# A change to a kernel

A Trainium2 kernel in raw Bass. Each change is traced through the code before it is run; then its result is given, and at the end why.

## The inputs

From the reference program:

~~~python
kernel_name = 'mk_conv_seq_d1_conv_nhwc96_fe286c'
_drawn_inputs = setup_inputs
def setup_inputs(seed: int = 0):
    np.random.seed(seed)
    _w = jnp.asarray
    def _rec_inputs():
        import jax
        import jax.numpy as jnp
        _gk = jax.random.key(seed)
        x = -9.26e-05 + 0.9999 * jax.random.normal(jax.random.fold_in(_gk, 1), (8, 512, 96, 96), jnp.float32)
        return x
    x = _rec_inputs()
    def _L0_conv_setup():
        import jax, jax.numpy as jnp
        import numpy as np
        B, C, H, W = (8, 512, 96, 96)
        CQ = C // 8
        NEG = jnp.float32(1e+30)
        ks = jax.random.split(jax.random.key(seed), 8)
        s = 0.05
        return {'x': jax.random.normal(ks[0], (B, C, H, W), jnp.float32), 'Wq': jax.random.normal(ks[1], (CQ, C), jnp.float32) * s, 'bq': jnp.zeros((CQ,), jnp.float32), 'Wk': jax.random.normal(ks[2], (CQ, C), jnp.float32) * s, 'bk': jnp.zeros((CQ,), jnp.float32), 'Wv': jax.random.normal(ks[3], (C, C), jnp.float32) * s, 'bv': jnp.zeros((C,), jnp.float32), 'gamma': jnp.full((1,), 0.1, jnp.float32)}
    _L0_conv_all = _L0_conv_setup()
    _L0_conv_in = {k: v for k, v in _L0_conv_all.items() if k in ('Wq', 'bq', 'Wk', 'bk', 'Wv', 'bv', 'gamma', )}
    del _L0_conv_all
    return {
        "x": x,
        "L0_conv_Wq": _L0_conv_in["Wq"],
        "L0_conv_bq": _L0_conv_in["bq"],
        "L0_conv_Wk": _L0_conv_in["Wk"],
        "L0_conv_bk": _L0_conv_in["bk"],
        "L0_conv_Wv": _L0_conv_in["Wv"],
        "L0_conv_bv": _L0_conv_in["bv"],
        "L0_conv_gamma": _L0_conv_in["gamma"],
    }
def setup_inputs(seed=0):
    import zlib
    import numpy as np
    out = dict(_drawn_inputs(seed))
    spreads = {'L0_conv_bq': (0.0, 0.321), 'L0_conv_bk': (0.0, 0.8), 'L0_conv_bv': (0.0, 0.8)}
    factors = {}
    for name, (base, spread) in spreads.items():
        noise = np.random.default_rng([zlib.crc32(name.encode()), seed]).standard_normal(out[name].shape)
        drawn = base * np.exp(spread * noise) if base else spread * noise
        out[name] = jnp.asarray(drawn.astype(out[name].dtype))
    for name, factor in factors.items():
        out[name] = (out[name] * factor).astype(out[name].dtype)
    return out
~~~

## The kernel

This version passes the check below.

~~~python
from contextlib import ExitStack
import concourse.bass as bass
from concourse import mybir
ALU = mybir.AluOpType
ACT = mybir.ActivationFunctionType
AX_X = mybir.AxisListType.X
F32 = mybir.dt.float32
F32R = mybir.dt.float32r
P = 128
N = 96
POS = N * N
ROWS = 4
CP = ROWS * N
CHUNKS = N // ROWS
ERING = 4
PRING = 3
PIECE = 2
PIECES = N // PIECE
CRING = 6
RRING = 3
CBANKS = 4
RBANKS = 3
A_FIRST, A_LAST = 6, 17
B_FIRST, B_LAST = 18, 22
B_EACH = 5
def a_chunks(n):
    return [2 * (n - A_FIRST), 2 * (n - A_FIRST) + 1] if A_FIRST <= n <= A_LAST else []
def b_groups(n):
    first = (n - B_FIRST) * B_EACH
    return list(range(first, min(first + B_EACH, CHUNKS))) if B_FIRST <= n <= B_LAST else []
def out_slot(n):
    return n % (CHUNKS - 1)
def criss_cross_attention(nc, x, x_col, x_row, wqk_t, wv_t, bqk, bv, gamma, out):
    B = x.shape[0]
    C = wv_t.shape[0]
    CT = C // P
    CQ = wqk_t.shape[1] // 2
    assert x.shape[1] == CHUNKS and x.shape[2] == P and x.shape[3] == CT * CP and 2 * CQ == P
    HALVES = 2
    halves = [slice(h * CT // HALVES, (h + 1) * CT // HALVES) for h in range(HALVES)]
    SLOT = CT * CP
    e_dram = nc.dram_tensor("e_scratch", (2, B, N, N, N), F32, kind="Internal").ap()
    ctx = ExitStack()
    with ctx:
        def sb(name, shape, dt=F32, at=None):
            return (at or ctx).enter_context(nc.sbuf_tensor(name, shape, dt))
        def sem(name):
            return ctx.enter_context(nc.semaphore(name))
        with ExitStack() as s1:
            XA = sb("XA", [P, 2, CT, CP], F32, s1)
            Sx = sb("Sx", [P, 2, CT, CP], F32R, s1)
            E = sb("E", [P, ERING, ROWS, N], F32, s1)
            KQ = sb("KQ", [P, POS], F32, s1)
            Kg = sb("Kg", [P, 2, CP], F32, s1)
            st = sb("st", [P, 4, N], F32, s1)
        with ExitStack() as s2:
            sb("below_raw", [P, 16, CT, CP], F32, s2)
            raw_v = sb("raw_v", [P, CT, C], F32, s2)
            raw_qk = sb("raw_qk", [P, CT, P], F32, s2)
        Y = sb("Y", [P, CHUNKS + 1, CT, CP])
        SX_SLOTS, E_SLOT, KQ_SLOT, KG_SLOT = (2, 3), 4, 5, 11
        Wv_hi = sb("Wv_hi", [P, CT, C], F32R)
        Wv_lo = sb("Wv_lo", [P, CT, C], F32R)
        Wqk_hi = sb("Wqk_hi", [P, CT, P], F32R)
        Wqk_lo = sb("Wqk_lo", [P, CT, P], F32R)
        XT_r = sb("XT_r", [P, RRING, PIECE, C])
        with ExitStack() as s3:
            XT_c = sb("XT_c", [P, CRING - RRING, PIECE, C], F32, s3)
        Sy = sb("Sy", [P, 2, CT, CP], F32R)
        Pe = sb("Pe", [N, PRING, ROWS, N])
        Pt = sb("Pt", [P, 2, CP])
        Q = sb("Q", [P, 2, CP])
        mx = sb("mx", [N, 2, N])
        zs = sb("zs", [N, 2, N])
        F = sb("F", [N, 2, N])
        ident = sb("ident", [N, N])
        bqk_sb = sb("bqk_sb", [P, 1])
        gamma_sb = sb("gamma_sb", [P, 1])
        bv_sb = sb("bv_sb", [P, CT])
        bank = [ctx.enter_context(nc.psum_tensor(f"bank{i}", [P, 512], F32)) for i in range(8)]
        oc_ps, or_ps, proj_ps = (*bank[0:3], bank[5]), bank[0:RBANKS], bank[3:5]
        ec_ps, t_ps = bank[5:7], bank[7]
        st_ps, f_ps = bank[5], bank[6]
        def qk_ps(a, m):
            return bank[3] if a == 0 and m % 2 else bank[5]
        def er_ps(a, m):
            return bank[4] if a == 0 and m % 2 else bank[6]
        def turns(a):
            return 2 if a == 0 else 1
        def column_piece(i):
            j = i % CRING
            return XT_r[:, j, :, :] if j < RRING else XT_c[:, j - RRING, :, :]
        wqk_in, wv_in, small_in = sem("wqk_in"), sem("wv_in"), sem("small_in")
        w_hi_made, w_lo_made, gbv_made = sem("w_hi_made"), sem("w_lo_made"), sem("gbv_made")
        ident_made, zeros_made = sem("ident_made"), sem("zeros_made")
        xt_zeroed, kg_zeroed = sem("xt_zeroed"), sem("kg_zeroed")
        xa_in = [sem(f"xa_in{j}") for j in range(2)]
        x_hi_made, x_lo_made, x_half_used = sem("x_hi_made"), sem("x_lo_made"), sem("x_half_used")
        qk_summed, kq_evicted = sem("qk_summed"), sem("kq_evicted")
        q_gathered, k_gathered = sem("q_gathered"), sem("k_gathered")
        e_summed, e_maxed, e_shifted = sem("e_summed"), sem("e_maxed"), sem("e_shifted")
        e_exped, c_masked, z_summed = sem("e_exped"), sem("c_masked"), sem("z_summed")
        e_stored = [sem(f"e_stored{j}") for j in range(ERING)]
        st_turned, st_step, st_exped = sem("st_turned"), sem("st_step"), sem("st_exped")
        f_turned, f_made = sem("f_turned"), sem("f_made")
        p_in = [sem(f"p_in{j}") for j in range(PRING)]
        p_scaled, p_turned, pt_made = sem("p_scaled"), sem("p_turned"), sem("pt_made")
        xtc_in = [sem(f"xtc_in{j}") for j in range(CRING)]
        xtr_in = [sem(f"xtr_in{j}") for j in range(RRING)]
        o_summed = sem("o_summed")
        c_moved_dve, c_moved_act, r_added = sem("c_moved_dve"), sem("c_moved_act"), sem("r_added")
        y_hi_made, y_lo_made = sem("y_hi_made"), sem("y_lo_made")
        proj_summed, out_made = sem("proj_summed"), sem("out_made")
        xres_in = [sem(f"xres_in{j}") for j in range(2)]
        out_stored = [sem(f"out_stored{j}") for j in range(2)]
        by_dma = (*xa_in, *e_stored, *p_in, *xtc_in, *xtr_in, *xres_in, *out_stored)
        by_pe = (x_half_used, qk_summed, e_summed, p_turned, o_summed, proj_summed)
        by_act = (x_hi_made, kq_evicted, q_gathered, e_exped, pt_made, c_moved_act, y_hi_made)
        by_dve = (x_lo_made, e_maxed, e_shifted, z_summed, c_moved_dve, r_added, y_lo_made, out_made, f_made)
        by_pool = (k_gathered, c_masked, p_scaled)
        START = {**{s: 16 for s in by_dma}, **{s: 8 for s in (*by_pe, *by_act, *by_dve, *by_pool)}}
        def past(s, n):
            return n + START[s]
        def e_no(a, i):
            return a * (2 * CHUNKS) + i + 1
        def p_no(b, i):
            return b * (2 * CHUNKS) + i + 1
        def o_no(b, i):
            return b * (2 * N) + i + 1
        def out_landed(eng, b, n):
            eng.wait_ge(out_stored[n % 2], past(out_stored[n % 2], 16 * (b * (CHUNKS // 2) + n // 2 + 1)))
        def e_landed(eng, a, i):
            eng.wait_ge(e_stored[i % ERING], past(e_stored[i % ERING], 16 * (a * (2 * CHUNKS // ERING) + i // ERING + 1)))
        def batches(eng, prologue, whole, last):
            prologue()
            for b in range(B - 1):
                whole(b)
            last(B - 1)
        block = ctx.enter_context(nc.Block())
        @block.sync
        def _(sp):
            for s in by_dma:
                sp.sem_inc(s, START[s])
            def load_xa(a, m, before=True):
                j = m % 2
                if m >= 2:
                    sp.wait_ge(x_lo_made, past(x_lo_made, (a * CHUNKS + m - 1) * HALVES))
                elif before:
                    out_landed(sp, a - 1, m)
                sp.dma_start(XA[:, j, :, :].rearrange("p t n -> p (t n)"), x[a, m, :, :]).then_inc(xa_in[j], 16)
            def store_row_energies(a, m):
                sp.wait_ge(e_exped, past(e_exped, e_no(a, m)))
                sp.dma_start(e_dram[1, a, :, m * ROWS:(m + 1) * ROWS, :], E[0:N, m % ERING, :, :])\
                    .then_inc(e_stored[m % ERING], 16)
            def store_column_energies(a, g):
                sp.wait_ge(c_masked, past(c_masked, a * CHUNKS + g + 1))
                sp.dma_start(e_dram[0, a, :, g * ROWS:(g + 1) * ROWS, :], E[0:N, g % ERING, :, :])\
                    .then_inc(e_stored[g % ERING], 16)
            def load_p(b, i):
                along, n = i // CHUNKS, i % CHUNKS
                sp.wait_ge(p_turned, past(p_turned, p_no(b, i - PRING)))
                e_landed(sp, b, n if along else CHUNKS + n)
                sp.dma_start(Pe[:, i % PRING, :, :], e_dram[along, b, :, n * ROWS:(n + 1) * ROWS, :])\
                    .then_inc(p_in[i % PRING], 16)
            def load_xtc(b, i):
                if i < RRING:
                    sp.wait_ge(o_summed, past(o_summed, o_no(b, -1)))
                elif i < CRING:
                    sp.wait_ge(proj_summed, past(proj_summed, b * (CHUNKS * CT)))
                else:
                    sp.wait_ge(o_summed, past(o_summed, o_no(b, (i - CRING) * PIECE + PIECE - 1)))
                sp.dma_start(column_piece(i)[0:N, :, :], x_col[b, :, i * PIECE:(i + 1) * PIECE, :])\
                    .then_inc(xtc_in[i % CRING], 16)
            def load_xtr(b, i):
                if i < RRING:
                    sp.wait_ge(o_summed, past(o_summed, o_no(b, (PIECES - CRING + i) * PIECE + PIECE - 1)))
                else:
                    sp.wait_ge(o_summed, past(o_summed, o_no(b, N + (i - RRING) * PIECE + PIECE - 1)))
                sp.dma_start(XT_r[0:N, i % RRING, :, :], x_row[b, :, i * PIECE:(i + 1) * PIECE, :])\
                    .then_inc(xtr_in[i % RRING], 16)
            def load_xres(b, n):
                if n in (0, CHUNKS - 1):
                    sp.wait_ge(x_lo_made, past(x_lo_made, min(b + (1 if n == 0 else 2), B) * CHUNKS * HALVES))
                    out_landed(sp, b - 1 if n == 0 else b, CHUNKS - 1 if n == 0 else 0)
                else:
                    sp.wait_ge(y_lo_made, past(y_lo_made, (b * CHUNKS + n) * HALVES))
                sp.dma_start(Y[:, out_slot(n), :, :].rearrange("p t n -> p (t n)"), x[b, n, :, :])\
                    .then_inc(xres_in[n % 2], 16)
            def store_out(b, n):
                sp.wait_ge(out_made, past(out_made, (b * CHUNKS + n + 1) * CT))
                sp.dma_start(out[b, n, :, :], Y[:, out_slot(n), :, :].rearrange("p t n -> p (t n)"))\
                    .then_inc(out_stored[n % 2], 16)
            def first_loads(b):
                for i in range(RRING):
                    load_xtc(b, i)
                for i in range(PRING):
                    load_p(b, i)
            def column_stage(b):
                for i in range(RRING, CRING):
                    load_xtc(b, i)
                load_xres(b, 0)
                for g in range(CHUNKS):
                    load_p(b, g + PRING)
                    for i in (2 * g + CRING, 2 * g + CRING + 1):
                        if i < PIECES:
                            load_xtc(b, i)
                        elif i < PIECES + RRING:
                            load_xtr(b, i - PIECES)
            def row_stage(b, more):
                load_p(b, CHUNKS + 3)
                load_xtr(b, 3)
                load_xtr(b, 4)
                load_p(b, CHUNKS + 4)
                load_xtr(b, 5)
                for n in range(CHUNKS):
                    a_now = a_chunks(n) if more else []
                    b_now = b_groups(n) if more else []
                    if n + 1 < CHUNKS:
                        load_xres(b, n + 1)
                    if more and n + 1 == A_FIRST:
                        load_xa(b + 1, 0)
                        load_xa(b + 1, 1)
                    if a_now and a_now[0]:
                        store_row_energies(b + 1, a_now[0] - 1)
                    if a_now and a_now[0] + 2 < CHUNKS:
                        load_xa(b + 1, a_now[0] + 2)
                    if 2 * n + 6 < PIECES:
                        load_xtr(b, 2 * n + 6)
                    if n + 5 < CHUNKS:
                        load_p(b, CHUNKS + n + 5)
                    if more and n == CHUNKS - 2:
                        first_loads(b + 1)
                    if a_now:
                        store_row_energies(b + 1, a_now[0])
                        if a_now[1] + 2 < CHUNKS:
                            load_xa(b + 1, a_now[1] + 2)
                    if b_now and b_now[0] == 0:
                        store_row_energies(b + 1, CHUNKS - 1)
                    for g in b_now[:3]:
                        store_column_energies(b + 1, g)
                    store_out(b, n)
                    if 2 * n + 7 < PIECES:
                        load_xtr(b, 2 * n + 7)
                    for g in b_now[3:]:
                        store_column_energies(b + 1, g)
            def prologue():
                sp.dma_start(raw_qk[:, :, :], wqk_t.rearrange("(t p) n -> p t n", p=P)).then_inc(wqk_in, 16)
                load_xa(0, 0, before=False)
                sp.dma_start(bqk_sb[:, :], bqk).then_inc(small_in, 16)
                sp.dma_start(gamma_sb[:, :], gamma.to_broadcast((P, 1))).then_inc(small_in, 16)
                sp.dma_start(bv_sb[:, :], bv).then_inc(small_in, 16)
                load_xa(0, 1, before=False)
                sp.dma_start(raw_v[:, :, :], wv_t.rearrange("(t p) n -> p t n", p=P)).then_inc(wv_in, 16)
                for m in range(CHUNKS):
                    if m + 2 < CHUNKS:
                        load_xa(0, m + 2)
                    if m:
                        store_row_energies(0, m - 1)
                store_row_energies(0, CHUNKS - 1)
                for g in range(CHUNKS):
                    store_column_energies(0, g)
                    if g == CHUNKS // 2:
                        first_loads(0)
            def whole(b):
                column_stage(b)
                row_stage(b, True)
            def last(b):
                column_stage(b)
                row_stage(b, False)
            batches(sp, prologue, whole, last)
            for j in range(2):
                sp.wait_ge(out_stored[j], past(out_stored[j], 16 * (CHUNKS // 2) * B))
        @block.gpsimd
        def _(pool):
            for s in by_pool:
                pool.sem_inc(s, START[s])
            def gather_k(a, g):
                if g == 0:
                    pool.wait_ge(kq_evicted, past(kq_evicted, (a + 1) * CHUNKS))
                    pool.wait_ge(kg_zeroed, a + 1)
                pool.wait_ge(e_summed, past(e_summed, e_no(a, CHUNKS + g - 2)))
                src = KQ[0:CQ, :].rearrange("p (h w) -> p w h", w=N)[:, g * ROWS:(g + 1) * ROWS, :]
                nc.gpsimd.tensor_copy(Kg[0:CQ, g % 2, :].rearrange("p (w h) -> p w h", w=ROWS), src)\
                    .then_inc(k_gathered, 1)
            def zero_kg(a, before=True):
                if before:
                    out_landed(pool, a - 1, KG_SLOT)
                    pool.wait_ge(p_scaled, past(p_scaled, p_no(a - 1, CHUNKS + B_FIRST + 3)))
                nc.gpsimd.memset(Kg[CQ:P, :, :], 0.0).then_inc(kg_zeroed, 1)
                pool.wait_ge(kg_zeroed, a + 1)
            def mask(a, g):
                pool.wait_ge(e_exped, past(e_exped, e_no(a, CHUNKS + g)))
                at = E[0:N, g % ERING, :, :]
                nc.gpsimd.affine_select(out=at, in_=at, compare_op=ALU.not_equal, fill=0.0, base=0,
                                        pattern=[[0, ROWS], [-1, N]], channel_multiplier=1).then_inc(c_masked, 1)
            def scale(b, i):
                along, n = i // CHUNKS, i % CHUNKS
                if n == 0:
                    pool.wait_ge(f_made, past(f_made, b * 2 + along + 1))
                pool.wait_ge(p_in[i % PRING], past(p_in[i % PRING], 16 * (b * (2 * CHUNKS // PRING) + i // PRING + 1)))
                f = F[:, along, n * ROWS:(n + 1) * ROWS].unsqueeze(2).to_broadcast((N, ROWS, N))
                nc.gpsimd.tensor_tensor(Pe[:, i % PRING, :, :], Pe[:, i % PRING, :, :], f, ALU.mult)\
                    .then_inc(p_scaled, 1)
            def zero_xt(b):
                pool.wait_ge(proj_summed, past(proj_summed, b * (CHUNKS * CT)))
                nc.gpsimd.memset(XT_c[N:P, :, :, :], 0.0).then_inc(xt_zeroed, 1)
            def column_stage(b):
                for i in range(PRING):
                    scale(b, i)
                zero_xt(b)
                for g in range(CHUNKS):
                    scale(b, g + PRING)
            def row_stage(b, more):
                scale(b, CHUNKS + 3)
                for n in range(CHUNKS):
                    b_now = b_groups(n) if more else []
                    if b_now and b_now[0] == 0:
                        zero_kg(b + 1)
                        gather_k(b + 1, 0)
                        gather_k(b + 1, 1)
                    for g in b_now[:3]:
                        if g + 2 < CHUNKS:
                            gather_k(b + 1, g + 2)
                        mask(b + 1, g)
                    if n + 4 < CHUNKS:
                        scale(b, CHUNKS + n + 4)
                    for g in b_now[3:]:
                        if g + 2 < CHUNKS:
                            gather_k(b + 1, g + 2)
                        mask(b + 1, g)
            def prologue():
                nc.gpsimd.memset(ident[:, :], 0.0).then_inc(ident_made, 1)
                pool.wait_ge(ident_made, 1)
                nc.gpsimd.affine_select(out=ident[:, :], in_=ident[:, :], compare_op=ALU.not_equal, fill=1.0,
                                        base=0, pattern=[[-1, N]], channel_multiplier=1).then_inc(ident_made, 1)
                pool.wait_ge(ident_made, 2)
                nc.gpsimd.memset(Q[CQ:P, :, :], 0.0).then_inc(zeros_made, 1)
                pool.wait_ge(zeros_made, 1)
                nc.gpsimd.memset(Pt[N:P, :, :], 0.0).then_inc(zeros_made, 1)
                nc.gpsimd.memset(XT_r[N:P, :, :, :], 0.0).then_inc(zeros_made, 1)
                pool.wait_ge(zeros_made, 3)
                zero_kg(0, before=False)
                gather_k(0, 0)
                gather_k(0, 1)
                for g in range(CHUNKS):
                    if g + 2 < CHUNKS:
                        gather_k(0, g + 2)
                    mask(0, g)
            def whole(b):
                column_stage(b)
                row_stage(b, True)
            def last(b):
                column_stage(b)
                row_stage(b, False)
            batches(pool, prologue, whole, last)
        @block.scalar
        def _(act):
            for s in by_act:
                act.sem_inc(s, START[s])
            def round_x(a, m, before=True):
                j = m % 2
                act.wait_ge(xa_in[j], past(xa_in[j], 16 * (a * (CHUNKS // 2) + m // 2 + 1)))
                if m == 0 and before:
                    for slot in SX_SLOTS:
                        out_landed(act, a - 1, slot)
                for h, cts in enumerate(halves):
                    if h == 0:
                        act.wait_ge(x_half_used, past(x_half_used, a * CHUNKS + m))
                    else:
                        act.wait_ge(qk_summed, past(qk_summed, a * CHUNKS + m))
                    nc.scalar.activation(Sx[:, 0, cts, :], XA[:, j, cts, :], ACT.Copy).then_inc(x_hi_made, 1)
            def evict_kq(a, m, before=True):
                ps = qk_ps(a, m)
                act.wait_ge(qk_summed, past(qk_summed, a * CHUNKS + m + 1))
                act.wait_ge(e_summed, past(e_summed, e_no(a, m - 2)))
                if m % 4 == 0 and before:
                    out_landed(act, a - 1, KQ_SLOT + m // 4)
                nc.scalar.activation(KQ[:, m * CP:(m + 1) * CP], ps[:, 0:CP], ACT.Identity, bias=bqk_sb[:, :])
                nc.scalar.activation(Q[0:CQ, m % 2, :], ps[CQ:P, 0:CP], ACT.Identity, bias=bqk_sb[CQ:P, :])\
                    .then_inc(kq_evicted, 1)
            def exponentials(a, i):
                act.wait_ge(e_shifted, past(e_shifted, e_no(a, i)))
                at = E[0:N, i % ERING, :, :]
                nc.scalar.activation(at, at, ACT.Exp).then_inc(e_exped, 1)
            def gather_q(a, g):
                if g == 0:
                    act.wait_ge(kq_evicted, past(kq_evicted, (a + 1) * CHUNKS))
                act.wait_ge(e_summed, past(e_summed, e_no(a, CHUNKS + g - 2)))
                src = KQ[CQ:P, :].rearrange("p (h w) -> p w h", w=N)[:, g * ROWS:(g + 1) * ROWS, :]
                nc.scalar.activation(Q[0:CQ, g % 2, :].rearrange("p (w h) -> p w h", w=ROWS), src, ACT.Copy)\
                    .then_inc(q_gathered, 1)
            def copy_turned(b, i):
                act.wait_ge(p_turned, past(p_turned, p_no(b, i)))
                act.wait_ge(o_summed, past(o_summed, o_no(b, (i - 2) * ROWS + ROWS - 1)))
                nc.scalar.activation(Pt[0:N, i % 2, :], t_ps[0:N, 0:CP], ACT.Copy).then_inc(pt_made, 1)
            def move_column(b, i):
                act.wait_ge(o_summed, past(o_summed, o_no(b, i)))
                to = Y[:, 1:, :, :].rearrange("p n t (r w) -> p t n r w", w=N)[:, :, :, :, i]
                for t in range(CT):
                    last = nc.scalar.activation(
                        to[:, t, :, :], oc_ps[i % CBANKS][:, t * N:(t + 1) * N].rearrange("p (n r) -> p n r", r=ROWS),
                        ACT.Copy)
                last.then_inc(c_moved_act, 1)
            def round_y(b, n):
                act.wait_ge(r_added, past(r_added, b * N + (n + 1) * ROWS))
                act.wait_ge(proj_summed, past(proj_summed, (b * CHUNKS + n) * CT))
                if n == 0:
                    act.wait_ge(o_summed, past(o_summed, o_no(b, N - 1)))
                for cts in halves:
                    nc.scalar.activation(Sy[:, 0, cts, :], Y[:, n + 1, cts, :], ACT.Copy).then_inc(y_hi_made, 1)
            def factors(a):
                act.wait_ge(st_step, a * 8 + 3)
                nc.scalar.activation(st[0:N, 1:3, :], st[0:N, 1:3, :], ACT.Exp).then_inc(st_exped, 1)
            def column_stage(b):
                copy_turned(b, 0)
                for j in range(2):
                    out_landed(act, b - 1, CHUNKS - 3 + j)
                act.wait_ge(y_lo_made, past(y_lo_made, b * CHUNKS * HALVES))
                for i in range(ERING):
                    e_landed(act, b, 2 * CHUNKS - ERING + i)
                act.wait_ge(f_made, past(f_made, b * 2 + 2))
                for g in range(CHUNKS):
                    copy_turned(b, g + 1)
                    move_column(b, g * ROWS + 1)
                    move_column(b, g * ROWS + 3)
            def row_stage(b, more):
                copy_turned(b, CHUNKS + 1)
                round_y(b, 0)
                copy_turned(b, CHUNKS + 2)
                for n in range(CHUNKS):
                    a_now = a_chunks(n) if more else []
                    b_now = b_groups(n) if more else []
                    if a_now:
                        evict_kq(b + 1, a_now[0])
                        round_x(b + 1, a_now[1])
                        exponentials(b + 1, a_now[0])
                        evict_kq(b + 1, a_now[1])
                    if more and n + 1 == A_FIRST:
                        round_x(b + 1, 0)
                    if a_now and a_now[1] + 1 < CHUNKS:
                        round_x(b + 1, a_now[1] + 1)
                    if b_now and b_now[0] == 0:
                        gather_q(b + 1, 0)
                        gather_q(b + 1, 1)
                    for g in b_now[:3]:
                        if g + 2 < CHUNKS:
                            gather_q(b + 1, g + 2)
                        exponentials(b + 1, CHUNKS + g)
                    if n + 1 < CHUNKS:
                        round_y(b, n + 1)
                    if n + 3 < CHUNKS:
                        copy_turned(b, CHUNKS + n + 3)
                    if a_now:
                        exponentials(b + 1, a_now[1])
                    for g in b_now[3:]:
                        if g + 2 < CHUNKS:
                            gather_q(b + 1, g + 2)
                        exponentials(b + 1, CHUNKS + g)
                if more:
                    factors(b + 1)
            def prologue():
                act.wait_ge(wqk_in, 16)
                nc.scalar.activation(Wqk_hi[:, :, :], raw_qk[:, :, :], ACT.Copy).then_inc(w_hi_made, 1)
                round_x(0, 0, before=False)
                act.wait_ge(small_in, 48)
                for m in range(CHUNKS):
                    if m + 1 < CHUNKS:
                        round_x(0, m + 1)
                    evict_kq(0, m, before=False)
                    if m:
                        exponentials(0, m - 1)
                exponentials(0, CHUNKS - 1)
                gather_q(0, 0)
                gather_q(0, 1)
                for g in range(CHUNKS):
                    if g + 2 < CHUNKS:
                        gather_q(0, g + 2)
                    exponentials(0, CHUNKS + g)
                factors(0)
            def whole(b):
                column_stage(b)
                row_stage(b, True)
            def last(b):
                column_stage(b)
                row_stage(b, False)
            batches(act, prologue, whole, last)
        @block.vector
        def _(dve):
            for s in by_dve:
                dve.sem_inc(s, START[s])
            def low_x(a, m):
                for h, cts in enumerate(halves):
                    dve.wait_ge(x_hi_made, past(x_hi_made, (a * CHUNKS + m) * HALVES + h + 1))
                    nc.vector.tensor_tensor(Sx[:, 1, cts, :], XA[:, m % 2, cts, :], Sx[:, 0, cts, :].bitcast(F32),
                                            ALU.subtract).then_inc(x_lo_made, 1)
            def low_y(b, n, h):
                dve.wait_ge(y_hi_made, past(y_hi_made, (b * CHUNKS + n) * HALVES + h + 1))
                nc.vector.tensor_tensor(Sy[:, 1, halves[h], :], Y[:, n + 1, halves[h], :],
                                        Sy[:, 0, halves[h], :].bitcast(F32), ALU.subtract).then_inc(y_lo_made, 1)
            def shift(a, i, before=True):
                along, n = 1 - i // CHUNKS, i % CHUNKS
                src = er_ps(a, n) if along else ec_ps[n % 2]
                ps = src[0:N, 0:CP].rearrange("p (r n) -> p r n", r=ROWS)
                m = mx[:, along, n * ROWS:(n + 1) * ROWS]
                dve.wait_ge(e_summed, past(e_summed, e_no(a, i)))
                nc.vector.tensor_reduce(m, ps, AX_X, ALU.max).then_inc(e_maxed, 1)
                if i == 0 and before:
                    out_landed(dve, a - 1, E_SLOT)
                e_landed(dve, a, i - ERING)
                dve.wait_ge(e_maxed, past(e_maxed, e_no(a, i)))
                nc.vector.tensor_tensor(E[0:N, i % ERING, :, :], ps, m.unsqueeze(2).to_broadcast((N, ROWS, N)),
                                        ALU.subtract).then_inc(e_shifted, 1)
            def sum_z(a, i):
                along, n = 1 - i // CHUNKS, i % CHUNKS
                if along:
                    dve.wait_ge(e_exped, past(e_exped, e_no(a, i)))
                else:
                    dve.wait_ge(c_masked, past(c_masked, a * CHUNKS + n + 1))
                nc.vector.tensor_reduce(zs[:, along, n * ROWS:(n + 1) * ROWS], E[0:N, i % ERING, :, :], AX_X, ALU.add)\
                    .then_inc(z_summed, 1)
            def factors(a, before=True):
                turned = st_ps[0:N, 0:2 * N].rearrange("p (k n) -> p k n", k=2)
                dve.wait_ge(st_turned, a + 1)
                if before:
                    out_landed(dve, a - 1, KG_SLOT)
                nc.vector.tensor_tensor(st[0:N, 0, :], turned[:, 0, :], mx[:, 0, :], ALU.max).then_inc(st_step, 1)
                dve.wait_ge(st_step, a * 8 + 1)
                nc.vector.tensor_tensor(st[0:N, 1, :], mx[:, 0, :], st[0:N, 0, :], ALU.subtract).then_inc(st_step, 1)
                nc.vector.tensor_tensor(st[0:N, 2, :], turned[:, 0, :], st[0:N, 0, :], ALU.subtract)\
                    .then_inc(st_step, 1)
            def factors_of_columns(a):
                turned = st_ps[0:N, 0:2 * N].rearrange("p (k n) -> p k n", k=2)
                steps = a * 8
                dve.wait_ge(z_summed, past(z_summed, e_no(a, 2 * CHUNKS - 1)))
                dve.wait_ge(st_exped, a + 1)
                nc.vector.tensor_tensor(st[0:N, 3, :], turned[:, 1, :], st[0:N, 2, :], ALU.mult).then_inc(st_step, 1)
                nc.vector.tensor_tensor(st[0:N, 0, :], st[0:N, 1, :], zs[:, 0, :], ALU.mult).then_inc(st_step, 1)
                dve.wait_ge(st_step, steps + 5)
                nc.vector.tensor_tensor(st[0:N, 0, :], st[0:N, 0, :], st[0:N, 3, :], ALU.add).then_inc(st_step, 1)
                nc.vector.tensor_scalar(st[0:N, 1:3, :], st[0:N, 1:3, :], gamma_sb[0:N, 0:1], None, ALU.mult)\
                    .then_inc(st_step, 1)
                dve.wait_ge(st_step, steps + 7)
                nc.vector.reciprocal(st[0:N, 3, :], st[0:N, 0, :]).then_inc(st_step, 1)
                dve.wait_ge(st_step, steps + 8)
                dve.wait_ge(p_scaled, past(p_scaled, p_no(a, -1)))
                nc.vector.tensor_tensor(F[:, 0, :], st[0:N, 1, :], st[0:N, 3, :], ALU.mult).then_inc(f_made, 1)
                nc.vector.tensor_tensor(st[0:N, 0, :], st[0:N, 2, :], st[0:N, 3, :], ALU.mult).then_inc(f_turned, 1)
            def factors_of_rows(a):
                dve.wait_ge(f_turned, a * 2 + 2)
                nc.vector.tensor_copy(F[:, 1, :], f_ps[0:N, 0:N]).then_inc(f_made, 1)
            def move_column(b, i):
                dve.wait_ge(o_summed, past(o_summed, o_no(b, i)))
                to = Y[:, 1:, :, :].rearrange("p n t (r w) -> p t n r w", w=N)[:, :, :, :, i]
                for t in range(CT):
                    last = nc.vector.tensor_copy(
                        to[:, t, :, :], oc_ps[i % CBANKS][:, t * N:(t + 1) * N].rearrange("p (n r) -> p n r", r=ROWS))
                last.then_inc(c_moved_dve, 1)
            def add_row(b, n, r):
                i = n * ROWS + r
                dve.wait_ge(o_summed, past(o_summed, o_no(b, N + i)))
                at = Y[:, n + 1, :, r * N:(r + 1) * N]
                nc.vector.tensor_tensor(at, or_ps[i % RBANKS][:, 0:CT * N].rearrange("p (t n) -> p t n", t=CT), at,
                                        ALU.add).then_inc(r_added, 1)
            def finish(b, n, c):
                dve.wait_ge(proj_summed, past(proj_summed, (b * CHUNKS + n) * CT + c + 1))
                if c == 0:
                    j = n % 2
                    dve.wait_ge(xres_in[j], past(xres_in[j], 16 * (b * (CHUNKS // 2) + n // 2 + 1)))
                at = Y[:, out_slot(n), c, :]
                nc.vector.scalar_tensor_tensor(at, proj_ps[c % 2][:, 0:CP], bv_sb[:, c:c + 1], at,
                                               op0=ALU.add, op1=ALU.add).then_inc(out_made, 1)
            def column_stage(b):
                for j in range(2):
                    out_landed(dve, b - 1, CHUNKS - 3 + j)
                for i in range(ERING):
                    e_landed(dve, b, 2 * CHUNKS - ERING + i)
                for g in range(CHUNKS):
                    move_column(b, g * ROWS)
                    move_column(b, g * ROWS + 2)
            def row_stage(b, more):
                dve.wait_ge(c_moved_act, past(c_moved_act, (b + 1) * (N // 2)))
                for r in range(ROWS):
                    add_row(b, 0, r)
                add_row(b, 1, 0)
                low_y(b, 0, 0)
                add_row(b, 1, 1)
                low_y(b, 0, 1)
                add_row(b, 1, 2)
                add_row(b, 1, 3)
                for n in range(CHUNKS):
                    a_now = a_chunks(n) if more else []
                    b_now = b_groups(n) if more else []
                    turn_now = more and n == CHUNKS - 1
                    finish(b, n, 0)
                    if b_now and b_now[0]:
                        sum_z(b + 1, CHUNKS + b_now[0] - 1)
                    if a_now:
                        low_x(b + 1, a_now[1])
                        shift(b + 1, a_now[0])
                    if b_now:
                        shift(b + 1, CHUNKS + b_now[0])
                    if turn_now:
                        sum_z(b + 1, 2 * CHUNKS - 1)
                        factors(b + 1)
                    finish(b, n, 1)
                    if b_now:
                        shift(b + 1, CHUNKS + b_now[1])
                        sum_z(b + 1, CHUNKS + b_now[0])
                    if turn_now:
                        factors_of_columns(b + 1)
                    if a_now:
                        sum_z(b + 1, a_now[0])
                    finish(b, n, 2)
                    if a_now:
                        if a_now[1] + 1 < CHUNKS:
                            low_x(b + 1, a_now[1] + 1)
                        shift(b + 1, a_now[1])
                    if more and n + 1 == A_FIRST:
                        low_x(b + 1, 0)
                    if b_now:
                        shift(b + 1, CHUNKS + b_now[2])
                        sum_z(b + 1, CHUNKS + b_now[1])
                    if turn_now:
                        factors_of_rows(b + 1)
                    finish(b, n, 3)
                    if n + 1 < CHUNKS:
                        low_y(b, n + 1, 0)
                    if n + 2 < CHUNKS:
                        add_row(b, n + 2, 0)
                    if n + 1 < CHUNKS:
                        low_y(b, n + 1, 1)
                    if n + 2 < CHUNKS:
                        add_row(b, n + 2, 1)
                    if b_now:
                        shift(b + 1, CHUNKS + b_now[3])
                        sum_z(b + 1, CHUNKS + b_now[2])
                    if n + 2 < CHUNKS:
                        add_row(b, n + 2, 2)
                        add_row(b, n + 2, 3)
                    if a_now:
                        sum_z(b + 1, a_now[1])
                    for g in b_now[4:]:
                        shift(b + 1, CHUNKS + g)
                        sum_z(b + 1, CHUNKS + g - 1)
            def prologue():
                dve.wait_ge(w_hi_made, 1)
                nc.vector.tensor_tensor(Wqk_lo[:, :, :], raw_qk[:, :, :], Wqk_hi[:, :, :].bitcast(F32),
                                        ALU.subtract).then_inc(w_lo_made, 1)
                low_x(0, 0)
                dve.wait_ge(wv_in, 16)
                nc.vector.tensor_copy(Wv_hi[:, :, :], raw_v[:, :, :]).then_inc(w_hi_made, 1)
                dve.wait_ge(w_hi_made, 2)
                nc.vector.tensor_tensor(Wv_lo[:, :, :], raw_v[:, :, :], Wv_hi[:, :, :].bitcast(F32), ALU.subtract)\
                    .then_inc(w_lo_made, 1)
                dve.wait_ge(small_in, 48)
                nc.vector.tensor_scalar(bv_sb[:, :], bv_sb[:, :], gamma_sb[:, 0:1], None, ALU.mult)\
                    .then_inc(gbv_made, 1)
                dve.wait_ge(gbv_made, 1)
                for m in range(CHUNKS):
                    if m + 1 < CHUNKS:
                        low_x(0, m + 1)
                    shift(0, m, before=False)
                    if m:
                        sum_z(0, m - 1)
                sum_z(0, CHUNKS - 1)
                for g in range(CHUNKS):
                    shift(0, CHUNKS + g)
                    if g:
                        sum_z(0, CHUNKS + g - 1)
                sum_z(0, 2 * CHUNKS - 1)
                factors(0, before=False)
                factors_of_columns(0)
                factors_of_rows(0)
            def whole(b):
                column_stage(b)
                row_stage(b, True)
            def last(b):
                column_stage(b)
                row_stage(b, False)
            batches(dve, prologue, whole, last)
        @block.tensor
        def _(pe):
            for s in by_pe:
                pe.sem_inc(s, START[s])
            def project_kq(a, m):
                ps = qk_ps(a, m)
                pe.wait_ge(kq_evicted, past(kq_evicted, a * CHUNKS + m + 1 - turns(a)))
                if m == 0:
                    pe.wait_ge(f_made, past(f_made, a * 2))
                for ct in range(CT):
                    if ct % (CT // HALVES) == 0:
                        pe.wait_ge(x_lo_made, past(x_lo_made, (a * CHUNKS + m) * HALVES + ct // (CT // HALVES) + 1))
                    for n, (w, lo) in enumerate(((Wqk_hi, 0), (Wqk_hi, 1), (Wqk_lo, 0))):
                        last = nc.tensor.matmul(ps[:, 0:CP], w[:, ct, :], Sx[:, lo, ct, :],
                                                start=(ct == 0 and n == 0), stop=(ct == CT - 1 and n == 2))
                    if ct == CT // HALVES - 1:
                        last.then_inc(x_half_used, 1)
                last.then_inc(qk_summed, 1)
            def row_energies(a, m):
                pe.wait_ge(kq_evicted, past(kq_evicted, a * CHUNKS + m + 1))
                pe.wait_ge(e_shifted, past(e_shifted, e_no(a, m - turns(a))))
                for r in range(ROWS):
                    last = nc.tensor.matmul(er_ps(a, m)[0:N, r * N:(r + 1) * N], Q[:, m % 2, r * N:(r + 1) * N],
                                            KQ[:, m * CP + r * N:m * CP + (r + 1) * N], start=True, stop=True)
                last.then_inc(e_summed, 1)
            def column_energies(a, g):
                pe.wait_ge(q_gathered, past(q_gathered, a * CHUNKS + g + 1))
                pe.wait_ge(k_gathered, past(k_gathered, a * CHUNKS + g + 1))
                pe.wait_ge(e_shifted, past(e_shifted, e_no(a, CHUNKS + g - 2)))
                for r in range(ROWS):
                    last = nc.tensor.matmul(ec_ps[g % 2][0:N, r * N:(r + 1) * N], Q[:, g % 2, r * N:(r + 1) * N],
                                            Kg[:, g % 2, r * N:(r + 1) * N], start=True, stop=True)
                last.then_inc(e_summed, 1)
            def turn_stats(a):
                pe.wait_ge(z_summed, past(z_summed, e_no(a, CHUNKS - 1)))
                pe.wait_ge(e_shifted, past(e_shifted, e_no(a, 2 * CHUNKS - 1)))
                nc.tensor.transpose(st_ps[0:N, 0:N], mx[:, 1, :], ident[:, :])
                nc.tensor.transpose(st_ps[0:N, N:2 * N], zs[:, 1, :], ident[:, :]).then_inc(st_turned, 1)
            def turn_factors(a):
                pe.wait_ge(f_turned, a * 2 + 1)
                nc.tensor.transpose(f_ps[0:N, 0:N], st[0:N, 0, :], ident[:, :]).then_inc(f_turned, 1)
            def turn(b, i):
                pe.wait_ge(p_scaled, past(p_scaled, p_no(b, i)))
                pe.wait_ge(pt_made, past(pt_made, p_no(b, i - 1)))
                for r in range(ROWS):
                    last = nc.tensor.transpose(t_ps[0:N, r * N:(r + 1) * N], Pe[:, i % PRING, r, :], ident[:, :])
                last.then_inc(p_turned, 1)
            def attend_column(b, g, r):
                i = g * ROWS + r
                j, u = i // PIECE, i % PIECE
                if r == 0:
                    pe.wait_ge(pt_made, past(pt_made, p_no(b, g)))
                if u == 0:
                    pe.wait_ge(xtc_in[j % CRING],
                               past(xtc_in[j % CRING], 16 * (b * (PIECES // CRING) + j // CRING + 1)))
                moved = c_moved_act if r % 2 else c_moved_dve
                pe.wait_ge(moved, past(moved, b * (N // 2) + (i - CBANKS) // 2 + 1))
                for ct in range(CT):
                    last = nc.tensor.matmul(oc_ps[i % CBANKS][:, ct * N:(ct + 1) * N],
                                            column_piece(j)[:, u, ct * P:(ct + 1) * P], Pt[:, g % 2, r * N:(r + 1) * N],
                                            start=True, stop=True)
                last.then_inc(o_summed, 1)
            def attend_row(b, n, r):
                i = n * ROWS + r
                j, u = i // PIECE, i % PIECE
                if r == 0:
                    pe.wait_ge(pt_made, past(pt_made, p_no(b, CHUNKS + n)))
                if u == 0:
                    pe.wait_ge(xtr_in[j % RRING],
                               past(xtr_in[j % RRING], 16 * (b * (PIECES // RRING) + j // RRING + 1)))
                if i < RBANKS:
                    pe.wait_ge(c_moved_act, past(c_moved_act, (b + 1) * (N // 2)))
                    pe.wait_ge(c_moved_dve, past(c_moved_dve, (b + 1) * (N // 2)))
                else:
                    pe.wait_ge(r_added, past(r_added, b * N + i - RBANKS + 1))
                for ct in range(CT):
                    last = nc.tensor.matmul(or_ps[i % RBANKS][:, ct * N:(ct + 1) * N],
                                            XT_r[:, j % RRING, u, ct * P:(ct + 1) * P],
                                            Pt[:, n % 2, r * N:(r + 1) * N], start=True, stop=True)
                last.then_inc(o_summed, 1)
            def project(b, n, c):
                pe.wait_ge(out_made, past(out_made, (b * CHUNKS + n) * CT + c - 1))
                at = slice(c * P, (c + 1) * P)
                for ct in range(CT):
                    if c == 0 and ct % (CT // HALVES) == 0:
                        pe.wait_ge(y_lo_made, past(y_lo_made, (b * CHUNKS + n) * HALVES + ct // (CT // HALVES) + 1))
                    for k, (w, lo) in enumerate(((Wv_hi, 0), (Wv_hi, 1), (Wv_lo, 0))):
                        last = nc.tensor.matmul(proj_ps[c % 2][:, 0:CP], w[:, ct, at], Sy[:, lo, ct, :],
                                                start=(ct == 0 and k == 0), stop=(ct == CT - 1 and k == 2))
                last.then_inc(proj_summed, 1)
            def column_stage(b):
                turn(b, 0)
                pe.wait_ge(r_added, past(r_added, b * N))
                pe.wait_ge(f_made, past(f_made, b * 2 + 2))
                for g in range(CHUNKS):
                    turn(b, g + 1)
                    for r in range(ROWS):
                        if g * ROWS + r == RRING * PIECE:
                            pe.wait_ge(xt_zeroed, b + 1)
                        attend_column(b, g, r)
            def row_stage(b, more):
                for n in range(2):
                    turn(b, CHUNKS + n + 1)
                    for r in range(ROWS):
                        attend_row(b, n, r)
                for n in range(CHUNKS):
                    a_now = a_chunks(n) if more else []
                    b_now = b_groups(n) if more else []
                    turn_now = more and n == CHUNKS - 1
                    if a_now:
                        project_kq(b + 1, a_now[0])
                    project(b, n, 0)
                    if a_now:
                        row_energies(b + 1, a_now[0])
                    if b_now:
                        column_energies(b + 1, b_now[0])
                    if turn_now:
                        turn_stats(b + 1)
                    project(b, n, 1)
                    if a_now:
                        project_kq(b + 1, a_now[1])
                    if b_now:
                        column_energies(b + 1, b_now[1])
                    project(b, n, 2)
                    if a_now:
                        row_energies(b + 1, a_now[1])
                    if b_now:
                        column_energies(b + 1, b_now[2])
                    if turn_now:
                        turn_factors(b + 1)
                    project(b, n, 3)
                    if n + 3 < CHUNKS:
                        turn(b, CHUNKS + n + 3)
                    if n + 2 < CHUNKS:
                        attend_row(b, n + 2, 0)
                        attend_row(b, n + 2, 1)
                    if b_now:
                        column_energies(b + 1, b_now[3])
                    if n + 2 < CHUNKS:
                        attend_row(b, n + 2, 2)
                        attend_row(b, n + 2, 3)
                    for g in b_now[4:]:
                        column_energies(b + 1, g)
            def prologue():
                pe.wait_ge(w_lo_made, 1)
                project_kq(0, 0)
                pe.wait_ge(zeros_made, 3)
                for m in range(CHUNKS):
                    if m + 1 < CHUNKS:
                        project_kq(0, m + 1)
                    row_energies(0, m)
                for g in range(CHUNKS):
                    column_energies(0, g)
                pe.wait_ge(w_lo_made, 2)
                pe.wait_ge(ident_made, 2)
                turn_stats(0)
                turn_factors(0)
            def whole(b):
                column_stage(b)
                row_stage(b, True)
            def last(b):
                column_stage(b)
                row_stage(b, False)
            batches(pe, prologue, whole, last)
def kernel(**inputs):
    import numpy as np
    import concourse.bacc as bacc
    from concourse.bass_utils import run_bass_kernel_spmd
    w = {k: np.asarray(v) for k, v in inputs.items()}
    x = w["x"]
    B, C, H, W = x.shape
    arrays = {
        "x": np.ascontiguousarray(x.reshape(B, C // P, P, CHUNKS, CP).transpose(0, 3, 2, 1, 4))
               .reshape(B, CHUNKS, P, C // P * CP),
        "x_col": np.ascontiguousarray(x.transpose(0, 2, 3, 1)),
        "x_row": np.ascontiguousarray(x.transpose(0, 3, 2, 1)),
        "wqk_t": np.ascontiguousarray(np.concatenate([w["L0_conv_Wk"], w["L0_conv_Wq"]], 0).T),
        "wv_t": np.ascontiguousarray(w["L0_conv_Wv"].T),
        "bqk": np.concatenate([w["L0_conv_bk"], w["L0_conv_bq"]])[:, None],
        "bv": np.ascontiguousarray(w["L0_conv_bv"].reshape(C // P, P).T),
        "gamma": w["L0_conv_gamma"][None, :],
    }
    nc = bacc.Bacc("TRN2", target_bir_lowering=False, num_devices=1)
    args = [nc.dram_tensor(f"in_{k}", a.shape, F32, kind="ExternalInput").ap() for k, a in arrays.items()]
    out = nc.dram_tensor("out", arrays["x"].shape, F32, kind="ExternalOutput").ap()
    criss_cross_attention(nc, *args, out)
    r = run_bass_kernel_spmd(nc, [{f"in_{k}": a for k, a in arrays.items()}], core_ids=[0])
    o = r.results[0]["out"].reshape(B, CHUNKS, P, C // P, CP)
    return np.ascontiguousarray(o.transpose(0, 3, 2, 1, 4)).reshape(B, C, H, W)
~~~

## The check

Each version is built for the chip and then run in the instruction-level simulator with its race detector on. The run must end, and the outputs must be finite and agree with the reference within bounds. A version can fail by a data race, a semaphore race, a deadlock, NaN or inf, wrong values, a read of memory that it has not written, or a refusal by the build. The simulator fills memory that was never written with NaN and refuses most reads of bytes that still belong to an earlier tile.

## Change 1, to the kernel above

~~~diff
--- before.py
+++ after.py
@@ -184,12 +184,9 @@
                     out_landed(sp, b - 1 if n == 0 else b, CHUNKS - 1 if n == 0 else 0)
                 else:
                     sp.wait_ge(y_lo_made, past(y_lo_made, (b * CHUNKS + n) * HALVES))
+                sp.wait_ge(out_made, past(out_made, (b * CHUNKS + n - 1) * CT))
                 sp.dma_start(Y[:, out_slot(n), :, :].rearrange("p t n -> p (t n)"), x[b, n, :, :])\
                     .then_inc(xres_in[n % 2], 16)
-            def store_out(b, n):
-                sp.wait_ge(out_made, past(out_made, (b * CHUNKS + n + 1) * CT))
-                sp.dma_start(out[b, n, :, :], Y[:, out_slot(n), :, :].rearrange("p t n -> p (t n)"))\
-                    .then_inc(out_stored[n % 2], 16)
             def first_loads(b):
                 for i in range(RRING):
                     load_xtc(b, i)
@@ -238,7 +235,6 @@
                         store_row_energies(b + 1, CHUNKS - 1)
                     for g in b_now[:3]:
                         store_column_energies(b + 1, g)
-                    store_out(b, n)
                     if 2 * n + 7 < PIECES:
                         load_xtr(b, 2 * n + 7)
                     for g in b_now[3:]:
@@ -408,6 +404,11 @@
                     act.wait_ge(o_summed, past(o_summed, o_no(b, N - 1)))
                 for cts in halves:
                     nc.scalar.activation(Sy[:, 0, cts, :], Y[:, n + 1, cts, :], ACT.Copy).then_inc(y_hi_made, 1)
+            def store_out(b, n):
+                act.wait_ge(out_made, past(out_made, (b * CHUNKS + n + 1) * CT))
+                out_landed(act, b, n - 2)
+                act.dma_start(out[b, n, :, :], Y[:, out_slot(n), :, :].rearrange("p t n -> p (t n)"))\
+                    .then_inc(out_stored[n % 2], 16)
             def factors(a):
                 act.wait_ge(st_step, a * 8 + 3)
                 nc.scalar.activation(st[0:N, 1:3, :], st[0:N, 1:3, :], ACT.Exp).then_inc(st_exped, 1)
@@ -448,6 +449,9 @@
                         exponentials(b + 1, CHUNKS + g)
                     if n + 1 < CHUNKS:
                         round_y(b, n + 1)
+                    if more and n == CHUNKS - 1:
+                        factors(b + 1)
+                    store_out(b, n)
                     if n + 3 < CHUNKS:
                         copy_turned(b, CHUNKS + n + 3)
                     if a_now:
@@ -456,8 +460,6 @@
                         if g + 2 < CHUNKS:
                             gather_q(b + 1, g + 2)
                         exponentials(b + 1, CHUNKS + g)
-                if more:
-                    factors(b + 1)
             def prologue():
                 act.wait_ge(wqk_in, 16)
                 nc.scalar.activation(Wqk_hi[:, :, :], raw_qk[:, :, :], ACT.Copy).then_inc(w_hi_made, 1)
~~~

### Trace

1. The diff by hunk.
- `load_xres` on SP gains `out_made >= (b*24+n-1)*4`; it guards Y slot n%23 and `xres_in[n%2]`.
- SP's `store_out` definition goes, with its `out_made` wait.
- SP's call in `row_stage` goes.
- ACT gains `store_out`, with waits on `out_made` and on the store of n-2, incrementing `out_stored[n%2]`.
- ACT calls it after `round_y(b, n+1)`; `factors(b+1)` moves ahead of it at n=23.
- The trailing `factors` call goes.

2. Is the store's data ready? `finish` increments `out_made` once per c, and the wait of `(b*24+n+1)*4` covers c=0..3 of chunk n. At b=0, n=0 it is 8+4=12, met only after four DVE completions. The DMA reads SBUF and writes DRAM from ACT, which the Trainium skill gives as an HWDGE issuer. The operand closes.

3. Can two stores confuse `out_stored`? The Trainium skill's DMA page warns that two DMAs in flight on one semaphore can meet a wait by partial counts. Here `out_landed(act, b, n - 2)` stands before each store. n=0: -2%2=0, -2//2=-1, value 16+16*12b, the whole earlier even set. n=1: -1//2=-1, likewise odd. n=23: chunk 21, 16+16*(12b+11). At most one store per semaphore is in flight. A reader's wait for chunk 21 is already satisfied whenever 23 is in flight, so no partial count can forge it.

4. What did the removed SP wait protect? Formerly `load_xres(n+1)` followed `store_out(n-1)`, whose value was (b*24+n)*4. The new wait for n+1 is (b*24+n)*4, the same. So the load of n waits for chunk n-2, whose `finish` had consumed `xres_in[n%2]`. n=0 asks for chunk 22 of b-1; n=1 for all of b-1; n=23 for chunk 21. At b=0, n=0 the value is 8-4=4, covered by START.

5. Slot reuse without SP's queue order. Load n=1..22 overwrites Y slot n, read by `low_y(n-1)`; `y_lo_made` covers it. Slot 0: n=23 waits for all `x_lo_made` and store 0 landed; the next n=0 waits for store 23 landed. XA, in slots 0 and 1, waits for stores 0 and 1. Sx waits for 2 and 3, E for 4, KQ for 5..10, Kg and `st` for 11. Column moves write slots 1..24 and wait for stores 21 and 22, which imply the earlier ones by step 3. Each is a completion wait, not an issue order.

6. Other SP work that may now run sooner: `load_xtc` 3..5 writes XT_c, whose bytes are Sy's (3072 floats each). It waits `proj_summed` for the whole batch, so the last Sy read is done. `first_loads` waits on `o_summed`, `p_turned` and `e_landed`. `load_xa(b+1,0)` gets past the former batch's `xa_in` use through store 0, issued by ACT after that `round_x`. These close on their own waits.

7. Does ACT block something `finish(b,n,3)` needs? At n=6, DVE ahead of it needs x highs and exponentials for rows 0 and 1: `sum_z(0)` needs `exponentials(0)`, and `shift(1)` needs `evict_kq(1)`; both precede `store_out`. `exponentials(1)` follows, but its `sum_z(1)` comes after finish 3. At n=19, groups 5..9: DVE needs exps 5 and 6 and shifts 5..7 before finish 3. ACT issues exps 5..7 and gathers up to 9 before the store. `shift(7)` needs column store 3, from iteration 18; `exponentials` of group 3 follows `store_out(18)`, whose `out_made` wait needs only finish(18,3), itself before `shift(3)`.

8. PE side: project 3 of chunk n waits on `finish(n,1)`; `turn(n+3)` and `attend_row(n+2)` need `copy_turned(n+2)`, done in the previous ACT trip. `copy_turned(n+3)` after the store blocks nothing needed by finish(n,3).

9. n=23: DVE's `factors_of_columns` waits `st_exped` between finish 1 and 2. Were `factors` still last, ACT would sit on store 23 for ever; the move puts it ahead. It waits only `st_step` 8a+3, made before finish 1. `turn_factors` then precedes project 3. No cycle. In batch 7, `more` is False and the call drops out.

10. SP's new wait at trip n asks for finish(n-1,3), ahead of all work of trip n. The final SP waits of 16*12*8 per semaphore match 96 stores each.

11. Weighing: the riskiest access is ACT's store sharing `out_stored` with many waiters; `out_landed(act, b, n - 2)` closes it, and the `factors` move closes the possible hang. No fault stands; the forecast is a pass.

Verdict before the run: it passes the check (chance of passing: 88 in 100).

### Result

The version passed the check. It also gave the right result on a Trainium2 chip.

## Why change 1 passed

A near version failed with a semaphore race:

~~~text
SemaphoreRace: DVE (I-23026) waits for semaphore $158 xres_in1 >= 1536, which can be met by SP (I-4307) (incremented it to 1536) and also by SP (I-4316) (incremented it to 1552): on hardware the wait may pass after either.
~~~

From that version to this one:

~~~diff
--- before.py
+++ after.py
@@ -185,4 +185,5 @@
                 else:
                     sp.wait_ge(y_lo_made, past(y_lo_made, (b * CHUNKS + n) * HALVES))
+                sp.wait_ge(out_made, past(out_made, (b * CHUNKS + n - 1) * CT))
                 sp.dma_start(Y[:, out_slot(n), :, :].rearrange("p t n -> p (t n)"), x[b, n, :, :])\
                     .then_inc(xres_in[n % 2], 16)
~~~

`load_xres` for chunks n and n-2 shares `xres_in[n % 2]`, so load n must be ordered after the wait of DVE's `finish(b, n-2, 0)`, or else after the increments of load n-2 that this wait counts. In the kernel before the change SP's own queue gave this: `store_out(b, n-2)`, with its wait on `out_made`, stood ahead of `load_xres(b, n)`. The change moves that store to ACT.

The near version moved it without a replacement. The wait of 1536 is 16 + 16*95, which is `finish(7, 21, 0)`. The two SP instructions raising the semaphore to 1536 and 1552 are then the loads of chunks 21 and 23 of batch 7.

Chunks 1 to 22 keep an order through `y_lo_made`, since DVE issues `low_y(n-1)` after `finish(n-2, 3)`. Chunk 23 takes the other branch: `x_lo_made` and store 0 landed, neither of which follows finish 21. In earlier batches SP's `store_column_energies` of trip 21 waits for work DVE issues after finish 21; in the last batch `more` is False and nothing does.

The added `sp.wait_ge(out_made, past(out_made, (b * CHUNKS + n - 1) * CT))` requires all four finishes of n-2. The message names the fault, a wait that either of two increments can meet; an increment ordered after the wait, or after the increments the wait counted, is safe.

The trace in hindsight. The forecast was right. Step 4 decided it: the new threshold for load n+1 equals the removed store's, and finish n-2 had consumed `xres_in[n%2]`. It did not isolate the exposed case, chunk 23 of the last batch.

Step 7 is false in "exponentials for rows 0 and 1": of the exponentials, DVE needs only `exponentials(0)` before finish 3 at n=6. Of the x highs it also needs chunk 2's, since `low_x(2)` stands ahead of finish 3; ACT issues `round_x(2)` before the store, so this blocks nothing. Its "DVE needs exps 5 and 6" at n=19 is short: `sum_z` of group 4 also comes before, so exponentials 4, 5 and 6 are needed. Group 4's is issued in ACT trip 18, after `store_out(18)`, so the conclusion stands.

The pass settles the deadlock doubts of steps 7 to 9 for this build. No step rested on left-out lines.

To carry over. When a store with its wait moves to another engine's queue, check which later loads on the old queue relied on that wait to keep a shared load semaphore one consumer ahead, especially in the special-case branch and the last batch.
